# A change to a kernel

A Trainium2 kernel in raw Bass. Each change is traced through the code before it is run; then its result is given, and at the end why.

## The inputs

The reference program's inputs, by name, type and shape:

~~~text
x: float32 [6250, 256]
src: int32 [100000]
dst: int32 [100000]
edge_attr_20: float32 [100000, 20]
L0_gnn_Wf1: float32 [20, 256]
L0_gnn_bf1: float32 [256]
L0_gnn_Wf2: float32 [256, 256]
L0_gnn_bf2: float32 [256]
L0_gnn_Wu1: float32 [256, 256]
L0_gnn_bu1: float32 [256]
L0_gnn_Wu2: float32 [256, 256]
L0_gnn_bu2: float32 [256]
L0_gnn_gamma: float32 [256]
L0_gnn_beta: float32 [256]
L0_mix_Wqkv: float32 [256, 768]
L0_mix_Wproj: float32 [256, 256]
L0_mix_bproj: float32 [256]
L0_mix_ln_g: float32 [256]
L0_mix_ln_b: float32 [256]
L0_mix_Wg1: float32 [256, 64]
L0_mix_bg1: float32 [64]
L0_mix_Wg2: float32 [64, 256]
L0_mix_bg2: float32 [256]
L0_ffn_W_fx: float32 [256, 512]
L0_ffn_b_fx: float32 [512]
L0_ffn_W_x: float32 [256, 512]
L0_ffn_b_x: float32 [512]
L0_ffn_W_slice: float32 [64, 64]
L0_ffn_b_slice: float32 [64]
L0_ffn_W_q: float32 [64, 64]
L0_ffn_W_k: float32 [64, 64]
L0_ffn_W_v: float32 [64, 64]
L0_ffn_W_out: float32 [512, 256]
L0_ffn_b_out: float32 [256]
L0_ffn_temperature: float32 [1, 8, 1, 1]
~~~

## The kernel

This version passes the check below. Parts that the changes do not touch are left out, as marked.

~~~python
from contextlib import ExitStack
import concourse.bass as bass
from concourse import mybir
from concourse.alu_op_type import AluOpType as ALU
F32 = mybir.dt.float32
F32R = mybir.dt.float32r
I32 = mybir.dt.int32
ACT = mybir.ActivationFunctionType
X = mybir.AxisListType.X
ds = bass.ds
P = 128
NODES, C = 6250, 256
CB = C // P
NT = -(-NODES // P)
TAIL = NODES - (NT - 1) * P
NPAD = NT * P
GT = 7
NG = NT // GT
GC = GT * P
HC = GC // 2
EDGES, EF = 100000, 20
ET = 8
EC = ET * P
NCH = 2 * -(-EDGES // (2 * EC))
EPAD = NCH * EC
# ... lines 26 to 31 left out
NW = NCH * WINDOWED
# ... lines 33 to 35 left out
HG = FH * FG
# ... lines 37 to 40 left out
def tail_cols(s, h):
    return max(0, min(HC, NODES - (NG - 1) * GC - h * HC))
def rows_of(t):
    return TAIL if isinstance(t, int) and t == NT - 1 else P
# ... lines 45 to 54 left out
def combine_moments(nc, dve, m, t0, n, step, base):
# ... lines 56 to 58 left out
    nc.vector.tensor_tensor(s, half(1), half(4), ALU.add).then_inc(step, 1)
    nc.vector.tensor_tensor(d, half(1), half(4), ALU.subtract).then_inc(step, 1)
    nc.vector.tensor_tensor(q, half(2), half(5), ALU.add).then_inc(step, 1)
    dve.wait_ge(step, base + 3)
    nc.vector.tensor_scalar(cut(m.mean), s, 0.5, None, ALU.mult).then_inc(step, 1)
    nc.vector.scalar_tensor_tensor(out=d, in0=d, scalar=0.25, in1=d, op0=ALU.mult,
                                   op1=ALU.mult).then_inc(step, 1)
    nc.vector.tensor_scalar(q, q, 1.0 / C, EPS, ALU.mult, ALU.add).then_inc(step, 1)
    dve.wait_ge(step, base + 6)
    nc.vector.tensor_tensor(cut(m.rstd), q, d, ALU.add).then_inc(step, 1)
MOMENT_STEPS = 7
def clear_table(eng, g, k):
    flat = g.sums_dram[k].rearrange("(p r) c -> p (r c)", p=P)
    width = g.zeros.shape[1]
    for n in range(CLEARS):
        eng.dma_start(flat[:, n * width:(n + 1) * width], g.zeros).then_inc(g.table_clear[k], 16)
def first_layernorm(nc, sem, sb, g):
# ... lines 76 to 81 left out
    stats = sem("a_stats")
# ... lines 83 to 85 left out
    rstd_ready = sem("a_rstd_ready")
# ... lines 87 to 97 left out
    with nc.Block() as block:
# ... lines 99 to 120 left out
        def _(act):
            with nc.allow_non_contiguous_dma(reason="bias columns: a few hundred elements"):
# ... lines 123 to 136 left out
        def _(dve):
# ... lines 138 to 143 left out
            def gather_stats(k):
                t0, n = parts[k]
                dve.wait_ge(x_in[k], 16)
                for t in range(t0, t0 + n):
                    nc.vector.bn_stats(m.raw[:, t, :], x[:, t, :]).then_inc(stats, 1)
                dve.wait_ge(stats, t0 + n)
# ... lines 150 to 152 left out
            def normalise(k):
                t0, n = parts[k]
                dve.wait_ge(std_ready, k + 1)
                nc.vector.reciprocal(m.rstd[:, t0:t0 + n], m.rstd[:, t0:t0 + n]).then_inc(rstd_ready, 1)
                dve.wait_ge(rstd_ready, k + 1)
                for t in range(t0, t0 + n):
                    nc.vector.tensor_scalar(xn[:, t, :], x[:, t, :], m.mean[:, t:t + 1],
                                            m.rstd[:, t:t + 1], ALU.subtract, ALU.mult).then_inc(xn_ready, 1)
# ... lines 161 to 177 left out
def mixing_weights(sb, g):
# ... lines 179 to 187 left out
    g.bg2 = sb("bg2", [P, CB], F32)
    g.wf2 = sb("wf2", [P, CB, C], F32)
    g.bf1 = sb("bf1", [P, CB], F32)
    return [
# ... lines 192 to 194 left out
        (g.bg2, as_columns(w["mix_bg2"])), (g.wf2, in_blocks(w["gnn_Wf2"])), (g.bf1, as_columns(w["gnn_bf1"]))]
# ... lines 196 to 211 left out
T_SCORES, K_SCORES = 0, 0
K_FOLD = K_SCORES + 4 * NG
T_GRAM, K_GRAM = T_SCORES + 4 * NG, K_FOLD + 1
T_CTX, K_CTX = T_GRAM + NT, K_GRAM + 4 * NG
# ... lines 216 to 226 stand in the diff
    HE = EC // 2
    PAIRS = ET // 2
    PER = ET // TABLES
# ... lines 230 to 235 left out
    src_f = sb("src_f", [P, NCH * ET], F32)
    to_trash = sb("to_trash", [P, NCH * ET], F32)
    trash_f = sb("trash_f", [P, 1], F32)
    dst_all = sb("dst_all", [P, NCH * ET], I32)
# ... lines 240 to 258 left out
    src_i = summed[0][:].rearrange("p t c -> p (t c)")[:, 0:NCH * ET].bitcast(I32)
    dst_w = gathered[0][:].rearrange("p t c -> p (t c)")[:, 0:NW]
    extremes = sb("extremes", [NCH, 2, WINDOWED], F32)
# ... lines 262 to 302 left out
    xn = sb("xn_stage", [P, GT, C], F32)
    res = sb("res_stage", [P, GT, C], F32)
    turnedT = sb("turnedT", [P, CB, GC], F32)
    ctx_m = sb("ctx_m", [P, CB, P], F32)
# ... lines 307 to 314 stand in the diff
    stage_in = sem("m_stage_in")
    t_made, t_free = sem("m_t_made"), sem("m_t_free")
    k_made, k_free = sem("m_k_made"), sem("m_k_free")
    stats = sem("m_stats")
# ... lines 319 to 321 left out
    rstd_ready = sem("m_rstd_ready")
# ... lines 323 to 325 left out
    gram_made = sem("m_gram_made")
    stage = sem("m_stage")
    x_in = sem("m_x_in")
    xhat_ready = sem("m_xhat_ready")
# ... lines 330 to 343 stand in the diff
            with eng.Fori(1, NG - 1) as s:
                group(k, s, share)
# ... lines 346 to 359 stand in the diff
            def load_stage(s):
                sp.dma_start(xn[:], split_rows(g.xn_dram, s * GT, GT)).then_inc(stage_in, 16)
            def load_window(c):
                if not is_first(c):
# ... lines 364 to 366 left out
                if not is_first(c):
# ... lines 368 to 371 left out
            def chunk(i, p, last, work):
                c = 2 * i + p
                if not is_first(i):
                    sp.wait_ge(same_ready, PAIRS * (c - 1))
                sp.dma_start(src_row[:, p, :],
                             g.src_rows[ds(c, 1), :].to_broadcast([P, EC])).then_inc(row_in[p], 16)
                for h in range(2):
                    if not is_first(c):
                        sp.wait_ge(attr_ready, 2 * (c - 1) + h + 1)
                    for copy in range(3):
                        sp.dma_start(attr[32 * copy:32 * copy + EF, h, :],
                                     g.attr_T[:, ds(c * EC + h * HE, HE)]).then_inc(attr_in[h], 16)
                if is_first(c):
                    sp.wait_ge(win_step, WIN_DONE)
                load_window(c)
# ... lines 387 to 400 stand in the diff
            def load_x(s):
                if not is_first(s):
                    sp.wait_ge(res_out, 16 * s)
                if isinstance(s, int) and s == NG - 1:
                    sp.dma_start(res[:, 0:GT - 1, :], split_rows(g.x_dram, s * GT, GT - 1)).then_inc(x_in, 16)
                    sp.dma_start(res[0:TAIL, GT - 1, :], g.x_dram[(NT - 1) * P:NODES, :]).then_inc(x_in, 16)
# ... lines 407 to 414 stand in the diff
                    load_stage(s + 1)
            sp.dma_start(src_i, g.src_cols).then_inc(cols_in, 16)
            sp.dma_start(dst_all[:], g.dst_cols).then_inc(cols_in, 16)
            sp.wait_ge(cleared, 2)
# ... lines 419 to 425 stand in the diff
        def _(pool):
            def gather(c, p, t):
                if t == 0:
                    pool.wait_ge(idx_ready, c + 1)
                if not (isinstance(c, int) and c < 2):
# ... lines 431 to 444 left out
                    nc.gpsimd.indirect_dma_start(
                        gathered[p][:, ET - WINDOWED + k, :], None, g.xn_dram,
                        bass.IndirectOffsetOnAxis(ap=late_idx[p][:, k:k + 1], axis=0)).then_inc(late_in, 16)
# ... lines 448 to 454 stand in the diff
                    if goes_on and t in AHEAD:
                        gather(c + 2, p, AHEAD[t])
                    if t == 0:
                        pool.wait_ge(out_ready, c + 1)
                    if t % 2 == 0:
                        pool.wait_ge(sum_ready, PAIRS * c + t // 2 + 1)
                    k = t % TABLES
                    if is_first(c) and t < TABLES:
                        pool.wait_ge(g.table_clear[k], 16 * CLEARS)
                    else:
                        pool.wait_ge(added[k], 16 * (PER * c + t // TABLES))
                    pool.sem_inc(passed, 1)
                    nc.gpsimd.indirect_dma_start(
                        g.sums_dram[k], bass.IndirectOffsetOnAxis(ap=out_idx[p][:, t:t + 1], axis=0),
                        summed[p][:, t, :], None, compute_op=ALU.add).then_inc(added[k], 16)
                if goes_on:
                    gather(c + 2, p, AHEAD[ET])
                if not last:
                    late_rows(i + p, 1 - p, narrow)
# ... lines 474 to 480 left out
            with pool.If(is_wide > 0):
                late_rows(0, 0, False)
                along(pool, lambda *a: chunk(False, *a))
            with pool.Else():
                late_rows(0, 0, True)
                along(pool, lambda *a: chunk(True, *a))
            for k in range(TABLES):
                pool.wait_ge(added[k], 16 * PER * NCH)
        @block.tensor
        def _(pe):
            T = nc.tensor
            def hidden(i, p, h):
                c = 2 * i + p
                pe.wait_ge(attr_ready, 2 * c + h + 1)
                for f in range(CB):
                    if not (is_first(c) and h == 0):
# ... lines 497 to 499 left out
            def filt(i, p, j):
# ... lines 501 to 504 left out
                if not (is_first(c) and j < 2):
# ... lines 506 to 513 left out
            def merge(i, p, j):
# ... lines 515 to 517 left out
                if j == 2:
                    if isinstance(c, int) and c == NCH - 1:
# ... lines 520 to 522 left out
                elif not (is_first(c) and j == 0):
# ... lines 524 to 529 left out
            def spread_rows(c):
                pe.wait_ge(spread_ready, c + 1)
                pe.wait_ge(window_in, 16 * WINDOWED * (c + 1))
                if not is_first(c):
# ... lines 534 to 537 left out
            def chunk(i, p, last, work):
                filt(i, p, 0)
                if not is_first(2 * i + p):
                    merge(i + p - 1, 1 - p, 3)
                work(0)
                filt(i, p, 1)
                merge(i, p, 0)
                if not last:
                    hidden(i + p, 1 - p, 0)
                work(1)
                filt(i, p, 2)
                merge(i, p, 1)
                work(2)
                if not last:
                    spread_rows(2 * i + p + 1)
                filt(i, p, 3)
                merge(i, p, 2)
                if not last:
                    hidden(i + p, 1 - p, 1)
                work(3)
# ... lines 558 to 562 left out
            def k_product(s, j):
                h, f = j // CB, j % CB
                for b in range(CB):
                    mm = T.matmul(bankK[:, 0:HC], g.wqkv[:, b, ds(C + f * P, P)],
                                  g.xT[:, b, ds(s * GC + h * HC, HC)], start=b == 0, stop=b == CB - 1)
                mm.then_inc(k_made, 1)
            def scores(s, slot):
                if slot < 4:
                    if slot == 0:
                        pe.wait_ge(stage_in, 16 * (s + 1))
                    pe.wait_ge(t_free, 1 + T_SCORES + 4 * s + slot)
                    tiles = pair_tiles(slot)
                    turn_rows(bankT, xn[:, tiles[0]:tiles[-1] + 1, :], len(tiles)).then_inc(t_made, 1)
                elif 5 <= slot < 9:
                    j = slot - 5
                    pe.wait_ge(t_free, 1 + T_SCORES + 4 * s + 4)
                    pe.wait_ge(k_free, 1 + K_SCORES + 4 * s + j)
                    k_product(s, j)
                if isinstance(s, int) and s == NG - 1 and slot == 10:
                    pe.wait_ge(k_free, 1 + K_FOLD)
                    for b in range(CB):
                        mm = T.matmul(bankK[0:GH, 0:1], g.wg1[:, b, :], g.ln_b[:, b:b + 1],
# ... lines 585 to 603 stand in the diff
                    rows = rows_of(s * GT + t)
                    for b in range(CB):
                        mm = T.matmul(bankG[:, ds(b * C, C)], xn[0:rows, t, ds(b * P, P)], e_node[0:rows, t % 2, :],
                                      start=is_first(s) and t == 0 and b == 0,
                                      stop=isinstance(s, int) and s == NG - 1 and t == GT - 1 and b == CB - 1,
                                      skip_group_check=True)
                    mm.then_inc(gram_made, 1)
            def context():
                pe.wait_ge(stage, 1)
                pe.wait_ge(k_free, 1 + K_CTX)
                for f in range(CB):
                    for b in range(CB):
# ... lines 616 to 621 stand in the diff
                    for f in range(CB):
                        mm = T.matmul(bankT[:, ds(b * C + f * P, P)], g.wq_t[:, f, ds(b * P, P)],
                                      ctx_m[:, f, :], start=True, stop=True)
# ... lines 625 to 630 stand in the diff
                    pe.wait_ge(t_free, 1 + t0 + k)
                    turn_rows(bankT, xhat[:, k % 2, :, :], len(pair_tiles(k))).then_inc(t_made, 1)
                if 5 <= slot < 7:
                    h = slot - 5
                    pe.wait_ge(t_free, 1 + t0 + 4)
                    pe.wait_ge(k_free, 1 + k0 + h)
                    for b in range(CB):
                        mm = T.matmul(bankK[0:GH, 0:HC], g.wg1f[:, b, :], turnedT[:, b, ds(h * HC, HC)],
                                      start=b == 0, stop=b == CB - 1)
                    mm.then_inc(k_made, 1)
                if 7 <= slot < 11:
                    j = slot - 7
                    h, f = j // CB, j % CB
                    pe.wait_ge(k_free, 1 + k0 + 2 + j)
                    T.matmul(bankK[:, 0:HC], g.wg2[:, ds(f * P, P)], hid[:, ds(h * HC, HC)],
                             start=True, stop=True).then_inc(k_made, 1)
                if 8 <= slot < 12:
                    j = slot - 8
                    h, f = j // CB, j % CB
                    pe.wait_ge(t_free, 1 + t0 + 4 + j)
                    for b in range(CB):
                        mm = T.matmul(bankT[:, 0:HC], g.wqm[:, b, ds(f * P, P)],
                                      g.xT[:, b, ds(s * GC + h * HC, HC)], start=b == 0, stop=b == CB - 1)
                    mm.then_inc(t_made, 1)
                if slot >= 12:
                    k = slot - 12
                    pe.wait_ge(t_free, 1 + t0 + 8)
                    pe.wait_ge(k_free, 1 + k0 + 6 + k)
                    for n, t in enumerate(pair_tiles(k)):
                        out = bankK[:, ds(n * C, C)]
                        T.matmul(out, g.ones2[:], g.bproj[:], start=True, stop=False)
                        for f in range(CB):
                            mm = T.matmul(out, gate[:, f, ds(t * P, P)], g.wproj[:, f, :],
                                          start=False, stop=f == CB - 1)
                    mm.then_inc(k_made, 1)
            pe.sem_inc(gram_made, 1)
            pe.wait_ge(win_step, 1)
            for k in range(WINDOWED):
                mm = T.transpose(bankT[0:NCH, ds(k * P, P)], dst_w.rearrange("p (c t) -> p t c", t=WINDOWED)[:, k, :],
                                 g.ident[:])
            mm.then_inc(win_turned, 1)
            pe.wait_ge(wf1_ready, 2)
# ... lines 673 to 679 stand in the diff
            A = nc.scalar
            def silu(i, p, h):
                c = 2 * i + p
                act.wait_ge(hid_made, 2 * c + h + 1)
                if not is_first(c):
                    act.wait_ge(filt_made, PAIRS * (c - 1) + 2 * h + 2)
                for f in range(CB):
                    A.activation(hidT[:, h, f, :], hps[f][:], ACT.Silu, bias=g.bf1[:, f:f + 1]).then_inc(hid_ready, 1)
            def copy_sums(i, p, j):
                c = 2 * i + p
                act.wait_ge(sum_made, PAIRS * c + j + 1)
                if not is_first(i):
                    for k in range(TABLES):
                        act.wait_ge(added[k], 16 * PER * (c - 1))
                A.activation(summed[p][:, ds(2 * j, 2), :], sps[:].rearrange("p (t c) -> p t c", c=C),
                             ACT.Copy).then_inc(sum_ready, 1)
            def high_attr(i, p, h):
                c = 2 * i + p
                act.wait_ge(attr_in[h], 48 * (c + 1))
                if not is_first(c):
                    act.wait_ge(hid_made, 2 * (c - 1) + h + 1)
                A.activation(attr_parts[:, h, :], attr[:, h, :], ACT.Copy).then_inc(attr_rounded, 1)
            def high_half(i, p, j):
                c = 2 * i + p
                act.wait_ge(msg_ready, PAIRS * c + j + 1)
                A.activation(msg_high[:, j % 2, :, :], msg[:, j % 2, :, :], ACT.Copy).then_inc(high_ready, 1)
            def copy_rows(c, p):
                act.wait_ge(spread_made, c + 1)
                if not (isinstance(c, int) and c < 2):
                    act.wait_ge(msg_ready, PAIRS * (c - 1))
                A.activation(gathered[p][:, ds(ET - WINDOWED, WINDOWED), :],
                             sps[:].rearrange("p (t c) -> p t c", c=C), ACT.Copy).then_inc(spread_out, 1)
            def chunk(i, p, last, work):
                if not is_first(2 * i + p):
                    copy_sums(i + p - 1, 1 - p, 3)
                if not last:
                    high_attr(i + p, 1 - p, 0)
                high_half(i, p, 0)
                work(0)
                copy_sums(i, p, 0)
                high_half(i, p, 1)
                if not last:
                    silu(i + p, 1 - p, 0)
                work(1)
                copy_sums(i, p, 1)
                if not last:
                    high_attr(i + p, 1 - p, 1)
                high_half(i, p, 2)
                work(2)
                if not last:
                    copy_rows(2 * i + p + 1, 1 - p)
                copy_sums(i, p, 2)
                high_half(i, p, 3)
                if not last:
                    silu(i + p, 1 - p, 1)
                work(3)
            def copy_turned(dst, c0, n):
                A.activation(dst[:, :, ds(c0, n * P)].rearrange("p f (t n) -> p f t n", n=P),
                             bankT[:, 0:n * C].rearrange("p (t f n) -> p f t n", f=CB, n=P),
                             ACT.Copy).then_inc(t_free, 1)
            def scores(s, slot):
                if slot < 4:
                    act.wait_ge(t_made, T_SCORES + 4 * s + slot + 1)
                    copy_turned(g.xT, s * GC + slot * 2 * P, len(pair_tiles(slot)))
                if isinstance(s, int) and s == NG - 1 and slot == 14:
# ... lines 745 to 756 stand in the diff
            def output(s, slot):
                t0, k0 = T_OUT + T_OUT_PER * s, K_OUT + K_OUT_PER * s
                if 1 <= slot < 5:
                    k = slot - 1
                    act.wait_ge(t_made, t0 + k + 1)
                    act.wait_ge(k_made, k0 - K_OUT_PER + 2)
                    copy_turned(turnedT, k * 2 * P, len(pair_tiles(k)))
                if 5 <= slot < 7:
                    h = slot - 5
                    act.wait_ge(k_made, k0 + h + 1)
                    A.activation(hid[:, ds(h * HC, HC)], bankK[0:GH, 0:HC], ACT.Gelu,
                                 bias=g.bg1f[:, 0:1]).then_inc(k_free, 1)
                if 7 <= slot < 11:
# ... lines 770 to 779 stand in the diff
            act.wait_ge(ends_out, 16)
            act.dma_start(ends_all.rearrange("p k n -> p (k n)"),
                         g.ends_dram.rearrange("(a k) n -> a (k n)", a=1).to_broadcast([P, 2 * NW])).then_inc(ends_in, 16)
            high_attr(0, 0, 0)
            high_attr(0, 0, 1)
            for k in range(1, TABLES):
                clear_table(act, g, k)
# ... lines 787 to 793 stand in the diff
            V = nc.vector
            def low_attr(i, p, h):
                c = 2 * i + p
# ... lines 797 to 804 left out
            def indicate(c):
                dve.wait_ge(dst_row_in, 16 * (c + 1))
                if not is_first(c):
# ... lines 808 to 817 left out
            def equal(i, p, t):
                c = 2 * i + p
                if t == 0:
                    dve.wait_ge(row_in[p], 16 * i + 16)
                    if not is_first(i):
# ... lines 823 to 826 left out
                op = V.scalar_tensor_tensor(out=rank_scr[:, t, :], in0=row, scalar=col, in1=g.earlier[:],
                                            op0=ALU.is_equal, op1=ALU.mult, accum_out=rank[:, t:t + 1])
                if t % 2:
                    op.then_inc(same_ready, 1)
            def out_rows(i, p):
                c = 2 * i + p
                dve.wait_ge(same_ready, PAIRS * c + PAIRS)
                V.scalar_tensor_tensor(out=redirect[:], in0=rank[:], scalar=0.0, in1=to_trash[:, ds(c * ET, ET)],
                                       op0=ALU.is_gt, op1=ALU.mult).then_inc(redirected, 1)
                dve.wait_ge(redirected, c + 1)
                if not is_first(i):
                    for k in range(TABLES):
                        dve.wait_ge(added[k], 16 * PER * (c - 1))
                V.tensor_tensor(out_idx[p][:], redirect[:], src_f[:, ds(c * ET, ET)], ALU.add).then_inc(out_ready, 1)
            def message(i, p, j):
# ... lines 842 to 849 left out
                if not (is_first(c) and j < 2):
                    dve.wait_ge(sum_made, PAIRS * c + j - 1)
                V.tensor_tensor(msg[:, j % 2, :, :], fps[j % 2][:].rearrange("p (t c) -> p t c", c=C),
                                gathered[p][:, ds(2 * j, 2), :], ALU.mult).then_inc(msg_ready, 1)
            def chunk(i, p, last, work):
                for j in range(PAIRS):
                    message(i, p, j)
                    if not last:
                        equal(i + p, 1 - p, 2 * j)
                        if j % 2 == 0:
                            low_attr(i + p, 1 - p, j // 2)
                    low_half(i, p, j)
                    if not last:
# ... lines 863 to 869 stand in the diff
                            late_columns(i + 1, p)
                    work(j)
                if not last:
                    out_rows(i + p, 1 - p)
            def scores(s, slot):
                if slot < 4:
                    if slot == 0:
                        dve.wait_ge(stage_in, 16 * (s + 1))
                    for t in pair_tiles(slot):
                        V.bn_stats(m.raw[:, s * GT + t, :], xn[:, t, :]).then_inc(stats, 1)
                if 5 <= slot < 9:
                    j = slot - 5
                    h, f = j // CB, j % CB
                    n = tail_cols(s, h) if isinstance(s, int) and s == NG - 1 else HC
                    dve.wait_ge(k_made, K_SCORES + 4 * s + j + 1)
                    V.tensor_reduce(g.k_max[:, f, ds(2 * s + h, 1)], bankK[:, 0:n], X, ALU.max).then_inc(k_free, 1)
                if not (isinstance(s, int) and s == NG - 1):
                    return
                if slot == 9:
                    dve.wait_ge(k_free, 1 + 4 * NG)
# ... lines 890 to 892 left out
                if slot == 10:
                    dve.wait_ge(k_made, K_FOLD + 1)
                    V.tensor_tensor(g.bg1f[:], bankK[0:GH, 0:1], g.bg1[:], ALU.add).then_inc(k_free, 1)
                    for b in range(CB):
                        V.tensor_scalar(g.wg1f[:, b, :], g.wg1[:, b, :], g.ln_g[:, b:b + 1], None,
                                        ALU.mult).then_inc(folded, 1)
# ... lines 899 to 903 left out
                if slot == 13:
                    dve.wait_ge(stats, NT)
                    combine_moments(nc, dve, m, 0, NT, step, 0)
                    dve.wait_ge(step, MOMENT_STEPS)
                    dve.sem_inc(var_ready, 1)
# ... lines 909 to 916 stand in the diff
                    V.tensor_copy(e_node[0:rows, t % 2, :], bankT[0:rows, 0:C]).then_inc(node_ready, 1)
                    dve.wait_ge(node_ready, GT * s + t + 1)
                    dve.sem_inc(t_free, 1)
            def context():
                dve.wait_ge(std_ready, 1)
                V.reciprocal(m.rstd[:], m.rstd[:]).then_inc(rstd_ready, 1)
                dve.wait_ge(gram_made, 1 + NT)
                V.tensor_copy(gramT.rearrange("p b n -> p (b n)"), bankG[:]).then_inc(stage, 1)
                dve.wait_ge(k_free, 1 + K_CTX)
                V.tensor_reduce(g.k_tot[:], g.k_sum[:], X, ALU.add).then_inc(stage, 1)
                dve.wait_ge(stage, 2)
                V.reciprocal(g.k_inv[:], g.k_tot[:]).then_inc(stage, 1)
                dve.wait_ge(stage, 3)
                dve.wait_ge(folded, CB + 1 + P // MD)
                dve.wait_ge(k_made, K_CTX + 1)
                for f in range(CB):
                    V.scalar_tensor_tensor(out=ctx_m[:, f, :], in0=bankK[:, ds(f * P, P)],
                                           scalar=g.k_inv[:, f:f + 1], in1=g.head_mask[:],
# ... lines 935 to 946 stand in the diff
                    before = t0 + slot - 1 if slot >= 2 else t0 - T_OUT_PER + slot + 3
                    dve.wait_ge(t_made, before)
                    for n, t in enumerate(pair_tiles(slot)):
                        op = V.tensor_scalar(xhat[:, slot % 2, n, :], xn[:, t, :], m.mean[:, ds(s * GT + t, 1)],
                                             m.rstd[:, ds(s * GT + t, 1)], ALU.subtract, ALU.mult)
                    op.then_inc(xhat_ready, 1)
                if 4 <= slot < 8:
                    k = slot - 4
                    if k == 0:
                        dve.wait_ge(x_in, 16 * (s + 1) + (16 if isinstance(s, int) and s == NG - 1 else 0))
                    tiles = pair_tiles(k)
                    here = slice(tiles[0], tiles[-1] + 1)
                    V.tensor_tensor(res[:, here, :], res[:, here, :], xn[:, here, :], ALU.add).then_inc(presum_ready, 1)
                if 8 <= slot < 12:
                    j = slot - 8
                    h, f = j // CB, j % CB
# ... lines 963 to 970 stand in the diff
                    here = slice(tiles[0], tiles[-1] + 1)
                    dve.wait_ge(presum_ready, 4 * s + k + 1)
                    dve.wait_ge(k_made, k0 + 6 + k + 1)
                    V.tensor_tensor(res[:, here, :], bankK[:, 0:len(tiles) * C].rearrange("p (t c) -> p t c", c=C),
                                    res[:, here, :], ALU.add).then_inc(res_ready, 1)
                    dve.wait_ge(res_ready, 4 * s + k + 1)
                    dve.sem_inc(k_free, 1)
# ... lines 978 to 984 stand in the diff
            for p in range(2):
                dst_columns(0, p)
                late_columns(0, p)
# ... lines 988 to 990 left out
            V.tensor_scalar(to_trash[:], src_f[:], trash_f[:, 0:1], -1.0, ALU.subtract, ALU.mult).then_inc(cols_ready, 1)
            dve.wait_ge(cols_ready, 3)
            dve.wait_ge(win_turned, 1)
            turned = bankT[0:NCH, 0:WINDOWED * P].rearrange("c (t e) -> c t e", e=P)
# ... lines 995 to 1010 left out
            V.tensor_scalar(window_row[:], ends_all[:, 0, :], trash_f[:, 0:1], float(-TRASH), ALU.add,
                            ALU.add).then_inc(win_step, 1)
            dve.wait_ge(win_step, 8)
            V.tensor_scalar(wide_i[:], widest[:], float(P), None, ALU.is_ge).then_inc(win_step, 1)
            indicate(0)
# ... lines 1016 to 1022 stand in the diff
    w_slice = sb("w_slice", [FD, FG], F32)
    b_x = sb("b_x", [FD, FH], F32)
# ... lines 1025 to 1027 left out
    bias = sb("slice_bias", [1, HG], F32)
# ... lines 1029 to 1050 left out
    stats = sem("u_stats")
# ... lines 1052 to 1055 left out
    part = [[sb(f"part{p}{k}", [P, GT, C], F32) for k in range(TABLES)] for p in range(2)]
# ... lines 1057 to 1059 left out
    raw = sb("bn_raw", [P, CB, 2 * NG, 6], F32)
    mv = sb("bn_mv", [P, CB, 2], F32)
    sd = sb("bn_sd", [P, CB], F32)
    scale = sb("bn_scale", [P, CB], F32)
# ... lines 1064 to 1071 left out
    with nc.Block() as block:
        @block.sync
        def _(sp):
            for s in range(NG):
                if s >= 2:
                    sp.wait_ge(turned, 4 * (s - 1))
                for k in range(TABLES):
                    sp.dma_start(part[s % 2][k][:], split_rows(g.sums_dram[k], s * GT, GT)).then_inc(parts_in[s % 2], 16)
            sp.dma_start(g.res[:], split_rows(g.res_dram, 0, NT)).then_inc(res_in, 16)
        @block.tensor
        def _(pe):
            pe.wait_ge(weights_in, 16 * len(weights))
            for s in range(NG):
                pe.wait_ge(agg_ready, s + 1)
                for k in range(4):
                    if 4 * s + k >= 2:
                        pe.wait_ge(turn_copied, 4 * s + k - 1)
                    for t in range(2 * k, min(2 * k + 2, GT)):
# ... lines 1090 to 1094 left out
                for w, src, bank, made, ready in ((g.wu1, aggT, ups, hid_made, hid_ready),
# ... lines 1096 to 1098 left out
                    for j in range(4):
# ... lines 1100 to 1102 left out
                        for b in range(CB):
                            mm = nc.tensor.matmul(bank[f][:, 0:HC], w[:, b, ds(f * P, P)], src[:, b, ds(h * HC, HC)],
# ... lines 1105 to 1107 left out
            pe.wait_ge(turn_copied, 4 * NG)
            pe.wait_ge(hid_ready, 4 * NG)
# ... lines 1110 to 1117 left out
            nc.tensor.matmul(g.ps[3][0:BIAS_ROWS, :], ends[:], bias[:], start=True, stop=True).then_inc(folded, 1)
            for s in range(NG):
                pe.wait_ge(norm_ready, CB * (s + 1))
                for k in range(4):
                    if 4 * s + k >= 2:
                        pe.wait_ge(back_ready, 4 * s + k - 1)
                    for t in range(2 * k, min(2 * k + 2, GT)):
# ... lines 1125 to 1129 left out
        def _(act):
            with nc.allow_non_contiguous_dma(reason="bias columns: a few hundred elements"):
# ... lines 1132 to 1140 left out
            for s in range(NG):
# ... lines 1142 to 1150 left out
                for j in range(4):
# ... lines 1152 to 1155 left out
                    nc.scalar.activation(hidT[:, f, ds(h * HC, HC)], ups[f][:, 0:HC], ACT.Silu,
                                         bias=g.bu1[:, f:f + 1]).then_inc(hid_ready, 1)
# ... lines 1158 to 1160 left out
            for s in range(NG):
                for f in range(CB):
                    cols = hT[:, f, ds(s * GC, GC)]
                    nc.scalar.activation(cols, cols, ACT.Identity, bias=shift[:, f:f + 1],
                                         scale=scale[:, f:f + 1]).then_inc(norm_ready, 1)
# ... lines 1166 to 1168 left out
        def _(dve):
            def fold_slices():
                dve.wait_ge(fold, 5)
                dve.wait_ge(folded, 1)
                nc.vector.tensor_tensor(heads(bias[:]), heads(g.ps[2][0:1, :]),
                                        b_slice[:].unsqueeze(1).to_broadcast([1, FH, FG]), ALU.add).then_inc(fold, 1)
                dve.wait_ge(fold, 6)
                nc.vector.tensor_tensor(heads(bias[:]), heads(bias[:]), wide(inv_temp[0:1, :], 1),
                                        ALU.mult).then_inc(fold, 1)
                for b in range(CB):
                    nc.vector.tensor_tensor(heads(w_logit[:, b, :]), heads(g.ps[b][:]), wide(inv_temp[:], P),
                                            ALU.mult).then_inc(logit_w, 1)
# ... lines 1181 to 1192 left out
            def gather_sums(s):
                dve.wait_ge(parts_in[s % 2], 32 * (s // 2 + 1))
                a, b = part[s % 2]
                nc.vector.tensor_tensor(a[:], a[:], b[:], ALU.add).then_inc(agg_ready, 1)
# ... lines 1197 to 1206 left out
            for s in range(NG):
                if s + 1 < NG:
                    gather_sums(s + 1)
                for j in range(4):
                    h, f = j // CB, j % CB
                    dve.wait_ge(h_made, 4 * s + j + 1)
                    nc.vector.tensor_scalar(hT[:, f, ds(s * GC + h * HC, HC)], hps[f][:, 0:HC],
                                            g.bu2[:, f:f + 1], None, ALU.add).then_inc(h_ready, 1)
                    dve.wait_ge(h_ready, 4 * s + j + 1)
                    n = HC if s < NG - 1 else tail_cols(s, h)
                    nc.vector.bn_stats(raw[:, f, 2 * s + h, :],
                                       hT[:, f, ds(s * GC + h * HC, n)]).then_inc(stats, 1)
            dve.wait_ge(stats, 4 * NG)
# ... lines 1220 to 1222 left out
            nc.vector.tensor_scalar(sd[:], mv[:, :, 1], EPS, None, ALU.add).then_inc(chain, 1)
# ... lines 1224 to 1227 left out
            nc.vector.tensor_tensor(scale[:], g.gamma[:], sd[:], ALU.mult).then_inc(chain, 1)
            dve.wait_ge(chain, 6)
            nc.vector.tensor_tensor(shift[:], mv[:, :, 0], scale[:], ALU.mult).then_inc(chain, 1)
# ... lines 1231 to 1233 left out
            for s in range(NG):
                for k in range(4):
                    n = 2 if k < 3 else 1
                    dve.wait_ge(back_made, 4 * s + k + 1)
                    here = g.res[:, ds(s * GT + 2 * k, n), :]
                    nc.vector.tensor_tensor(here, bps[k % 2][:, 0:n * C].rearrange("p (t c) -> p t c", c=C),
                                            here, ALU.add).then_inc(back_ready, 1)
                    dve.wait_ge(back_ready, 4 * s + k + 1)
                    for t in range(s * GT + 2 * k, s * GT + 2 * k + n):
# ... lines 1243 to 1247 left out
def slice_tokens(nc, sem, sb, g):
# ... lines 1249 to 1285 left out
    def is_known(t, bound):
        return isinstance(t, int) and t < bound
# ... lines 1288 to 1298 left out
    with nc.Block() as block:
# ... lines 1300 to 1352 left out
        def _(act):
            A = nc.scalar
            def copy_xT(t, r):
                act.wait_ge(turned, t + 1)
                A.activation(xTh[r % 2][:], blocks(tps[:, 0:C]), ACT.Copy).then_inc(xT_high, 1)
            def expo(t, r):
                act.wait_ge(shifted, t + 1)
                A.activation(ex[r][:], ex[r][:], ACT.Exp).then_inc(exp_ready, 1)
# ... lines 1361 to 1364 left out
            def round_both(t, r):
# ... lines 1366 to 1368 left out
                A.activation(x2h[r % 2][:], x2[r][:], ACT.Copy).then_inc(x_high, 1)
                act.wait_ge(w_ready, t + 1)
                for k in range(2):
                    cols = ds(k * HG // 2, HG // 2)
                    A.activation(wh[r % 2][:, cols], ex[r][:, cols], ACT.Copy).then_inc(w_high, 1)
# ... lines 1374 to 1387 left out
        def _(pool):
            G = nc.gpsimd
            def low_halves(t, r):
                pool.wait_ge(x_high, t + 1)
                G.tensor_tensor(x2l[r % 2][:], x2[r][:], x2h[r % 2][:].bitcast(F32), ALU.subtract).then_inc(x_low, 1)
                for k in range(2):
                    cols = ds(k * HG // 2, HG // 2)
# ... lines 1395 to 1403 left out
        def _(dve):
            V = nc.vector
            def normalise(t, r):
                if not is_known(t, RING):
                    dve.wait_ge(x_low, t - RING + 1)
                V.tensor_scalar(x2[r][:, 0:C], g.res[:, t, :], m.mean[:, ds(t, 1)], m.rstd[:, ds(t, 1)],
                                ALU.subtract, ALU.mult).then_inc(x2_ready, 1)
# ... lines 1411 to 1414 left out
            def shift(t, r):
# ... lines 1416 to 1418 left out
                V.tensor_tensor(heads(ex[r][:]), heads(lps[r % 2][:]), wide(neg_max[r % 2][:]),
                                ALU.add).then_inc(shifted, 1)
            def divide(t, r):
                dve.wait_ge(exp_ready, t + 1)
                V.tensor_reduce(tot[r % 2][:], heads(ex[r][:]), X, ALU.add).then_inc(sum_ready, 1)
# ... lines 1424 to 1426 left out
                V.tensor_tensor(heads(ex[r][:]), heads(ex[r][:]), wide(tot[r % 2][:]), ALU.mult).then_inc(w_ready, 1)
# ... lines 1428 to 1444 left out
def slice_attention(nc, sem, sb, g):
# ... lines 1446 to 1472 left out
    with nc.Block() as block:
# ... lines 1474 to 1481 left out
        def _(dve):
            V = nc.vector
            for q in range(HGB):
                V.tensor_scalar(norm[:, q, 0:1], acc[q][:, C:C + 1], EPS, None, ALU.add).then_inc(vec, 1)
# ... lines 1486 to 1488 left out
            for q in range(HGB):
                V.tensor_scalar(tok[:, q, :], acc[q][:, 0:XW], norm[:, q, 1:2], None, ALU.mult).then_inc(vec, 1)
# ... lines 1491 to 1503 left out
            V.tensor_tensor(heads(at[:]), heads(g.ps[7][0:FG, :]), wide(neg[:]), ALU.add).then_inc(vec, 1)
            dve.wait_ge(expo, 1)
            V.tensor_reduce(tot[:], heads(at[:]), X, ALU.add).then_inc(vec, 1)
# ... lines 1507 to 1509 left out
            V.tensor_tensor(heads(at[:]), heads(at[:]), wide(tot[:]), ALU.mult).then_inc(vec, 1)
# ... lines 1511 to 1518 left out
        def _(act):
            act.wait_ge(vec, 18)
            nc.scalar.activation(at[:], at[:], ACT.Exp, scale=float(FD) ** -0.5).then_inc(expo, 1)
# ... lines 1522 to 1563 left out
def slice_output(nc, sem, sb, g):
# ... lines 1565 to 1575 left out
    with nc.Block() as block:
# ... lines 1577 to 1599 left out
        def _(dve):
# ... lines 1601 to 1609 left out
            def add(k):
# ... lines 1611 to 1613 left out
                nc.vector.tensor_tensor(here, yps[k % 8][:, 0:n * C].rearrange("p (t c) -> p t c", c=C), here,
                                        ALU.add).then_inc(ready, 1)
# ... lines 1616 to 1635 left out
        def sem(name):
            return ctx.enter_context(nc.semaphore(name))
        def sb(name, shape, dt):
            return ctx.enter_context(nc.sbuf_tensor(name, shape, dt))
# ... lines 1640 to 1716 left out
~~~

## The check

Each version is built for the chip and then run in the instruction-level simulator with its race detector on. The run must end, and the outputs must be finite and agree with the reference within bounds. A version can fail by a data race, a semaphore race, a deadlock, NaN or inf, wrong values, a read of memory that it has not written, or a refusal by the build. The simulator fills memory that was never written with NaN and refuses most reads of bytes that still belong to an earlier tile.

## Change 1, to the kernel above

~~~diff
--- before.py
+++ after.py
@@ -216,11 +216,15 @@
 T_OUT, K_OUT = T_CTX + 1, K_CTX + 1
 T_OUT_PER, K_OUT_PER = 8, 10
 SLOTS = 16
-PASS_CHUNKS = (2, 4, 6)
-PASS_START = (0, NG, 3 * NG)
-PASSES_END = 6 * NG
+EXP_SLOTS = (1, 2, 5, 6)
+GRAM_SLOT = 7
+PASS_CHUNKS = (4, 4, 6)
+PASS_START = (0, 2 * NG, 4 * NG)
+assert 7 * NG == NCH // 2
 def is_first(v):
     return isinstance(v, int) and v == 0
+def is_known(v, value):
+    return isinstance(v, int) and v == value
 def pair_tiles(k):
     return range(2 * k, min(2 * k + 2, GT))
 def messages_and_attention(nc, sem, sb, g):
@@ -307,8 +311,6 @@
     xhat = sb("xhat", [P, 2, 2, C], F32)
     e_node, gramT = xhat[:, 0, :, :], xhat[:, 1, :, :]
     hid = sb("hid", [GH, GC], F32)
-    half_bg2 = sb("half_bg2", [P, CB], F32)
-    half_ready = sem("m_half_ready")
     gate = g.gate
     bankT, bankK, bankG = g.ps[5], g.ps[6], g.ps[7]
     m = g.mom
@@ -330,14 +332,15 @@
     presum_ready = sem("m_presum_ready")
     res_ready = sem("m_res_ready")
     res_out = sem("m_res_out")
-    def along(eng, chunk, scores=None, gram=None, context=None, output=None):
+    def along(eng, chunk, scores=None, gram=None, output=None):
         def group(k, s, share):
             places = 4 * PASS_CHUNKS[k]
             def step(place):
                 for slot in range(-(-SLOTS * place // places), -(-SLOTS * (place + 1) // places)):
                     share(s, slot)
             for n in range(PASS_CHUNKS[k]):
-                chunk(PASS_START[k] + PASS_CHUNKS[k] // 2 * s + n // 2, n % 2, False,
+                i = PASS_START[k] + PASS_CHUNKS[k] // 2 * s + n // 2
+                chunk(i, n % 2, is_known(i, NCH // 2 - 1) and n % 2 == 1,
                       (lambda q: step(4 * n + q)) if share else (lambda q: None))
         def groups(k, share):
             group(k, 0, share)
@@ -346,14 +349,7 @@
             group(k, NG - 1, share)
         groups(0, scores)
         groups(1, gram)
-        if context:
-            context()
         groups(2, output)
-        with eng.Fori(PASSES_END, NCH // 2 - 1) as i:
-            chunk(i, 0, False, lambda q: None)
-            chunk(i, 1, False, lambda q: None)
-        chunk(NCH // 2 - 1, 0, False, lambda q: None)
-        chunk(NCH // 2 - 1, 1, True, lambda q: None)
     with nc.Block() as block:
         @block.sync
         def _(sp):
@@ -387,14 +383,18 @@
                 for q in range(PAIRS):
                     work(q)
             def scores(s, slot):
-                if slot == 12:
+                if slot == 12 and not is_known(s, NG - 1):
                     sp.wait_ge(t_made, T_SCORES + 4 * s + 4)
                     sp.wait_ge(stats, GT * s + GT)
-                    load_stage(0 if isinstance(s, int) and s == NG - 1 else s + 1)
+                    load_stage(s + 1)
             def gram(s, slot):
-                if slot == 12:
-                    sp.wait_ge(gram_made, 1 + GT * s + GT)
-                    load_stage(0 if isinstance(s, int) and s == NG - 1 else s + 1)
+                if slot == 0:
+                    if is_first(s):
+                        sp.wait_ge(t_made, T_SCORES + 4 * NG)
+                        sp.wait_ge(stats, NT)
+                    else:
+                        sp.wait_ge(gram_made, 1 + GT * s)
+                    load_stage(s)
             def store_res(s):
                 sp.wait_ge(res_ready, 4 * s + 4)
                 sp.dma_start(split_rows(g.res_dram, s * GT, GT), res[:]).then_inc(res_out, 16)
@@ -407,8 +407,12 @@
                 else:
                     sp.dma_start(res[:], split_rows(g.x_dram, s * GT, GT)).then_inc(x_in, 16)
             def output(s, slot):
-                if slot == 4 and not is_first(s):
-                    store_res(s - 1)
+                if slot == 0 and is_first(s):
+                    sp.wait_ge(gram_made, 1 + NT)
+                    load_stage(0)
+                if slot == 4:
+                    if not is_first(s):
+                        store_res(s - 1)
                     load_x(s)
                 if slot == 12 and not (isinstance(s, int) and s == NG - 1):
                     sp.wait_ge(presum_ready, 4 * s + 4)
@@ -419,7 +423,7 @@
             for copy in range(3):
                 sp.dma_start(wf1_raw[32 * copy:32 * copy + EF, :], g.w["gnn_Wf1"]).then_inc(wf1_in, 16)
             load_stage(0)
-            along(sp, chunk, scores, gram, lambda: load_x(0), output)
+            along(sp, chunk, scores, gram, output)
             store_res(NG - 1)
             sp.wait_ge(res_out, 16 * NG)
         @block.gpsimd
@@ -448,7 +452,7 @@
             REST, AHEAD = {0: 3, 1: 4, 3: 5}, {5: 0, 7: 1, ET: 2}
             def chunk(narrow, i, p, last, work):
                 c = 2 * i + p
-                goes_on = not (isinstance(i, int) and i == NCH // 2 - 1)
+                goes_on = not (is_known(i, NCH // 2 - 1))
                 for t in range(ET):
                     if not last and t in REST:
                         gather(c + 1, 1 - p, REST[t])
@@ -585,19 +589,20 @@
                                       start=b == 0, stop=b == CB - 1)
                     mm.then_inc(k_made, 1)
             def gram(s, slot):
-                if slot < 4:
-                    pe.wait_ge(k_free, 1 + K_GRAM + 4 * s + slot)
-                    k_product(s, slot)
-                if 4 <= slot < 4 + GT:
-                    t = slot - 4
+                if slot in EXP_SLOTS:
+                    j = EXP_SLOTS.index(slot)
+                    pe.wait_ge(k_free, 1 + K_GRAM + 4 * s + j)
+                    k_product(s, j)
+                if GRAM_SLOT <= slot < GRAM_SLOT + GT:
+                    t = slot - GRAM_SLOT
                     pe.wait_ge(k_free, 1 + K_GRAM + 4 * s + 4)
                     pe.wait_ge(t_free, 1 + T_GRAM + GT * s + t)
                     rows = rows_of(s * GT + t)
                     for f in range(CB):
                         mm = T.transpose(bankT[0:rows, ds(f * P, P)], turnedT[:, f, ds(t * P, rows)], g.ident[:])
                     mm.then_inc(t_made, 1)
-                if 5 <= slot < 5 + GT:
-                    t = slot - 5
+                if GRAM_SLOT < slot <= GRAM_SLOT + GT:
+                    t = slot - GRAM_SLOT - 1
                     if t == 0:
                         pe.wait_ge(stage_in, 16 * (NG + s + 1))
                     pe.wait_ge(node_ready, GT * s + t + 1)
@@ -616,6 +621,7 @@
                         mm = T.matmul(bankK[:, ds(f * P, P)], gramT[:, b, ds(f * P, P)],
                                       g.wqkv[:, b, ds(2 * C + f * P, P)], start=b == 0, stop=b == CB - 1)
                 mm.then_inc(k_made, 1)
+            def queries():
                 pe.wait_ge(k_free, 1 + K_OUT)
                 pe.wait_ge(t_free, 1 + T_CTX)
                 for b in range(CB):
@@ -625,6 +631,10 @@
                 mm.then_inc(t_made, 1)
             def output(s, slot):
                 t0, k0 = T_OUT + T_OUT_PER * s, K_OUT + K_OUT_PER * s
+                if is_first(s) and slot == 0:
+                    context()
+                if is_first(s) and slot == 1:
+                    queries()
                 if 1 <= slot < 5:
                     k = slot - 1
                     pe.wait_ge(xhat_ready, 4 * s + k + 1)
@@ -673,7 +683,7 @@
             hidden(0, 0, 0)
             hidden(0, 0, 1)
             spread_rows(0)
-            along(pe, chunk, scores, gram, context, output)
+            along(pe, chunk, scores, gram, output)
             merge(NCH // 2 - 1, 1, 3)
         @block.scalar
         def _(act):
@@ -745,12 +755,13 @@
                     act.wait_ge(var_ready, 1)
                     A.activation(m.rstd[:], m.rstd[:], ACT.Sqrt).then_inc(std_ready, 1)
             def gram(s, slot):
-                if slot < 4:
-                    h, f = slot // CB, slot % CB
+                if slot in EXP_SLOTS:
+                    j = EXP_SLOTS.index(slot)
+                    h, f = j // CB, j % CB
                     n = tail_cols(s, h) if isinstance(s, int) and s == NG - 1 else HC
                     if is_first(s):
                         act.wait_ge(maxed, CB)
-                    act.wait_ge(k_made, K_GRAM + 4 * s + slot + 1)
+                    act.wait_ge(k_made, K_GRAM + 4 * s + j + 1)
                     act.wait_ge(t_made, T_GRAM + GT * s)
                     A.activation(turnedT[:, f, ds(h * HC, n)], bankK[:, 0:n], ACT.Exp, bias=g.neg_k_max[:, f:f + 1],
                                  accum_out=g.k_sum[:, f, ds(2 * s + h, 1)]).then_inc(k_free, 1)
@@ -770,10 +781,8 @@
                     j = slot - 7
                     h, f = j // CB, j % CB
                     act.wait_ge(k_made, k0 + 2 + j + 1)
-                    if is_first(s) and j == 0:
-                        act.wait_ge(half_ready, 1)
-                    A.activation(gate[:, f, ds(h * HC, HC)], bankK[:, 0:HC], ACT.Tanh, scale=0.5,
-                                 bias=half_bg2[:, f:f + 1]).then_inc(k_free, 1)
+                    A.activation(gate[:, f, ds(h * HC, HC)], bankK[:, 0:HC], ACT.Sigmoid,
+                                 bias=g.bg2[:, f:f + 1]).then_inc(k_free, 1)
             act.wait_ge(win_step, WIN_ENDS)
             with nc.allow_non_contiguous_dma(reason="four hundred numbers"):
                 act.dma_start(g.ends_dram.rearrange("k (c t) -> c k t", t=WINDOWED), extremes[:]).then_inc(ends_out, 16)
@@ -787,7 +796,7 @@
             silu(0, 0, 0)
             silu(0, 0, 1)
             copy_rows(0, 0)
-            along(act, chunk, scores, gram, None, output)
+            along(act, chunk, scores, gram, output)
             copy_sums(NCH // 2 - 1, 1, 3)
         @block.vector
         def _(dve):
@@ -863,7 +872,7 @@
                         equal(i + p, 1 - p, 2 * j + 1)
                         if j == 0:
                             indicate(2 * i + p + 1)
-                    if not (isinstance(i, int) and i == NCH // 2 - 1):
+                    if not (is_known(i, NCH // 2 - 1)):
                         if j == 2:
                             dst_columns(i + 1, p)
                         if j == 3:
@@ -909,8 +918,8 @@
             def gram(s, slot):
                 if is_first(s) and slot == 0:
                     dve.wait_ge(std_ready, 1)
-                if 4 <= slot < 4 + GT:
-                    t = slot - 4
+                if GRAM_SLOT <= slot < GRAM_SLOT + GT:
+                    t = slot - GRAM_SLOT
                     rows = rows_of(s * GT + t)
                     dve.wait_ge(t_made, T_GRAM + GT * s + t + 1)
                     dve.wait_ge(gram_made, 1 + GT * s + max(t - 1, 0))
@@ -935,12 +944,16 @@
                                            op0=ALU.mult, op1=ALU.mult).then_inc(stage, 1)
                 dve.wait_ge(stage, 3 + CB)
                 dve.sem_inc(k_free, 1)
+                dve.wait_ge(rstd_ready, 1)
+            def queries():
                 dve.wait_ge(t_made, T_CTX + 1)
-                V.tensor_scalar(g.wqm[:], bankT[:].rearrange("p (b n) -> p b n", b=CB), 0.5, None,
-                                ALU.mult).then_inc(t_free, 1)
-                dve.wait_ge(rstd_ready, 1)
+                V.tensor_copy(g.wqm[:], bankT[:].rearrange("p (b n) -> p b n", b=CB)).then_inc(t_free, 1)
             def output(s, slot):
                 t0, k0 = T_OUT + T_OUT_PER * s, K_OUT + K_OUT_PER * s
+                if is_first(s) and slot == 0:
+                    context()
+                if is_first(s) and slot == 1:
+                    queries()
                 if slot < 4:
                     if slot == 0:
                         dve.wait_ge(stage_in, 16 * (2 * NG + s + 1))
@@ -963,8 +976,7 @@
                     dve.wait_ge(t_made, t0 + 4 + j + 1)
                     dve.wait_ge(k_free, 1 + k0 + 2 + j + 1)
                     cols = gate[:, f, ds(h * HC, HC)]
-                    V.scalar_tensor_tensor(out=cols, in0=cols, scalar=1.0, in1=bankT[:, 0:HC], op0=ALU.add,
-                                           op1=ALU.mult).then_inc(t_free, 1)
+                    V.tensor_tensor(cols, bankT[:, 0:HC], cols, ALU.mult).then_inc(t_free, 1)
                 if slot >= 12:
                     k = slot - 12
                     tiles = pair_tiles(k)
@@ -978,7 +990,6 @@
             dve.sem_inc(t_free, 1)
             dve.sem_inc(k_free, 1)
             V.memset(wf1_raw[:], 0.0).then_inc(cleared, 1)
-            V.tensor_scalar(half_bg2[:], g.bg2[:], 0.5, None, ALU.mult).then_inc(half_ready, 1)
             dve.wait_ge(cols_in, 32)
             V.tensor_copy(dst_w.rearrange("p (c t) -> p c t", t=WINDOWED),
                           dst_all[:].rearrange("p (c t) -> p c t", t=ET)[:, :, ET - WINDOWED:ET]).then_inc(win_step, 1)
@@ -1016,7 +1027,7 @@
             for t in range(ET):
                 equal(0, 0, t)
             out_rows(0, 0)
-            along(dve, chunk, scores, gram, context, output)
+            along(dve, chunk, scores, gram, output)
 def update_nodes(nc, sem, sb, g):
     w = g.w
     wx_t = sb("wx_t", [FD, FH, C], F32)
~~~

### Trace

**1. Hunks in order.**
- Constants: `PASS_CHUNKS` becomes (4, 4, 6), `PASS_START` (0, 2·NG, 4·NG); `EXP_SLOTS`, `GRAM_SLOT` and `is_known` are new.
- `half_bg2` and `half_ready` go.
- `along` loses `context` and its tail loop; `last` is computed inside `group`.
- sync: stage loads move to gram slot 0 and output slot 0 (`xn`, `stage_in`); `load_x(0)` moves to slot 4 (`res`, `x_in`).
- gpsimd: `goes_on` is reworded.
- tensor: gram slots are renumbered (bankK, bankT, bankG); `context` is split into `context` and `queries` at output slots 0 and 1.
- scalar: exp slots change; the gate becomes Sigmoid with `g.bg2`.
- vector: gram slots, the split, `tensor_copy` to `g.wqm`, `tensor_tensor` on the gate, and removal of the halving op.

**2. Chunk coverage.** NT = 49, NG = 7, NCH = 2·49 = 98. Pass 0 gives i = 2s + n//2, 0..13. Pass 1 gives 14 + 2s + n//2, 14..27. Pass 2 gives 28 + 3s + n//2, 28..48. At s = 6, n = 5, i = 48 is a Python int and `last` is True. n = 4 gives i = 48, p = 0, not last. Inside the `Fori` s is at most 5, so i is at most 45 and no symbolic i needs the end treatment. `merge` tests c == NCH - 1 on an int, 97. Every chunk runs once, with the same flags as the removed tail gave.

**3. Slot spread.** Passes 0 and 1 have 16 places, so slot = place. Pass 2 has 24 places: slot 0 at place 0, slot 1 at place 1, slot 4 at place 6, slot 7 at place 10, slot 12 at place 18, slot 15 at place 22. Each slot occurs once per group.

**4. Stage load counts.** The initial load plus scores s = 0..5 make 7 loads, value 112. Gram adds 7, and PE waits `16 * (NG + s + 1)`: 128 at s = 0, 224 at s = 6. Output slot 0 adds one (240), matching DVE's `16 * (2 * NG + s + 1)` at s = 0; slot 12 adds six more, 336, matching s = 6.

**5. Can a load overwrite `xn` that is still read?** Gram s = 0 waits `t_made` 28 and `stats` 49: all transposes and statistics. Gram s waits `gram_made` 1 + 7s; the 1 is `pe.sem_inc(gram_made, 1)`. At s = 3 that is 22, so products of groups 0..2 are done. Output waits 50. Each such value implies that the previous load was already observed through `stage_in`, so two loads never share a wait. Closed.

**6. Can the sync queue deadlock?** Engines in chunk c need attr and source rows of c+1 (`equal(i + p, 1 - p, ...)`, `hidden(i + p, 1 - p, 0)`), which sync issues only in its own chunk c+1. So a sync wait in chunk c must rest on engine work of chunk c-1 or earlier, or on work of chunk c that needs no load of c+1.
- Gram slot 0 waits for PE slot 14 of the previous group, in its fourth chunk, c-1. Sync has already issued the loads of chunk c, since `work(q)` follows them. Closed.
- Output slot 0 waits 1 + NT, PE gram slot 14, again chunk c-1.
- Scores slot 12 (fourth chunk) waits for slot 3 (first chunk).
- Output slot 4 (second chunk) waits for DVE slot 15 of the previous group; slot 12 (fifth chunk) waits for slot 7 (third chunk).
None reaches into its own chunk.

**7. Gram exps.** PE slots 1, 2, 5, 6 wait `k_free` 1 + K_GRAM + 4s + j; ACT uses the same slots and increments once each. PE slot 2 in work(2) needs ACT slot 1 in work(1). ACT first runs `copy_sums(i, p, 0)`, `high_half(i, p, 1)` and `silu(next, 0)`, fed by merge 0, filt 1 and hidden(next, 0), all before PE work(1). Slot 7 waits for the fourth exp in slot 6. At s = 0 the base holds: the fold's `k_free` gives 1 + K_FOLD + 1 = 1 + K_GRAM. `turnedT` is rewritten after `t_made` T_GRAM + 7s, so earlier transposes are through.

**8. Gram tiles.** PE transposes t at slot 7+t and multiplies t at 8+t, last at 14. DVE copies t at 7+t after `gram_made` 1 + 7s + max(t-1, 0). t = 2 at slot 9 needs product 0, issued at slot 8; t = 6 at slot 13 needs product 4, slot 12. PE slot 8 wants `t_free` after t = 0, from DVE work(3) of the preceding chunk; that needs filt 3, spread and merge 2, all issued by PE before its work(3). At s = 6 the tail is 106 rows: exps cover 448 + 426 = 874 columns, and tile 6 reads 768..873. All written.

**9. Context inside slot 0.** Does DVE wait for PE while PE waits for DVE? DVE waits `gram_made` 50 (previous group), copies `gramT` and raises `stage` to 1. PE waits `stage` 1 and `k_free` 1 + K_CTX, multiplies, raises `k_made` to K_CTX + 1. DVE makes `ctx_m` and raises `k_free` to 1 + K_OUT. Before work(0) DVE needs filt 0 and the next chunk's loads; step 6 leaves sync free. No cycle.

**10. Aliases of `xhat`.** `e_node` is `xhat[:, 0]` and `gramT` is `xhat[:, 1]`. DVE slot 0 writes half 0 after `gram_made` 50, past the last reader of `e_node`. Slot 1 writes half 1 after `dve.wait_ge(k_made, K_CTX + 1)`, which closes PE's reads of `gramT`. `rstd_ready` is waited at the end of `context`, before the first `xhat` op reads `m.rstd`.

**11. Queries.** PE slot 1 waits `k_free` 1 + K_OUT and `t_free` 1 + T_CTX, writes bankT, raises `t_made` to T_CTX + 1. DVE copies to `g.wqm` and raises `t_free` to 1 + T_OUT, exactly what PE's first `turn_rows` awaits. That one also needs `xhat_ready` 1, made in DVE slot 0. ACT's first copy waits t0 + 1, not the queries' count. `g.wqm` is first read at slot 8 behind later `t_free` values.

**12. Gate arithmetic.** Before: (tanh(z/2) + 1)·q/2. After: sigmoid(z)·q, with the 0.5 dropped both from `wqm` and from scale and bias. These are equal. `tensor_tensor` has one PSUM input, within the Trainium skill's PSUM limit of one for VectorE. It waits for the Sigmoid's `k_free` count 1 + k0 + 2 + j + 1.

**13. Who writes `g.bg2` for ACT?** It is in the list from `mixing_weights`, immediately before `g.bf1`. The load and wait lines are omitted, but the previous version's DVE read it with no printed local wait, and ACT reads `g.bf1` from the same list in `silu`. No remaining line names `half_ready`. The Sigmoid table changes load cost, not operand rules.

**14. `res` and `load_x(0)`.** It is issued at sync slot 4, read at DVE slot 4 after `x_in` 16. For s = 1 the store waits `res_ready` 4 and the next load waits `res_out` 16. The last store follows `along`. Closed.

**15. Weighing.** Counts, aliases and ordering close. The riskiest new access is DVE's `xhat` write over `gramT` in slot 1 while the context product might still read it; `dve.wait_ge(k_made, K_CTX + 1)` closes it. What remains uncertain is the dtype of `gate` and omitted setup lines. The forecast is a pass.

Verdict before the run: it passes the check (chance of passing: 85 in 100).

### Result

The version passed the check.

## Why change 1 passed

A near version deadlocked:

~~~text
DeadlockException: Deadlock detected!
simulate(): machine quiescent with 5 timeline(s) still parked — deadlock:
  Core 0: SP waits for PE, PE waits for DVE, DVE waits for SP.
  The program has branches, so an instruction said to be still to come may never run.
  Core 0: SP is stuck at I-1164 (DMACopy, kernel.py:357): m_gram_made (Sem176) is 6 and must be >= 8. PE I-11834 (Matmult, kernel.py:604) would add 1, but comes 12 instructions after I-11818, where PE is stuck; 15 more instructions would add to it.
[cut]
~~~

From that version to this one:

~~~diff
--- before.py
+++ after.py
@@ -384,12 +384,16 @@
                     work(q)
             def scores(s, slot):
-                if slot == 12:
+                if slot == 12 and not is_known(s, NG - 1):
                     sp.wait_ge(t_made, T_SCORES + 4 * s + 4)
                     sp.wait_ge(stats, GT * s + GT)
-                    load_stage(0 if isinstance(s, int) and s == NG - 1 else s + 1)
+                    load_stage(s + 1)
             def gram(s, slot):
-                if slot == 15:
-                    sp.wait_ge(gram_made, 1 + GT * s + GT)
-                    load_stage(0 if isinstance(s, int) and s == NG - 1 else s + 1)
+                if slot == 0:
+                    if is_first(s):
+                        sp.wait_ge(t_made, T_SCORES + 4 * NG)
+                        sp.wait_ge(stats, NT)
+                    else:
+                        sp.wait_ge(gram_made, 1 + GT * s)
+                    load_stage(s)
             def store_res(s):
                 sp.wait_ge(res_ready, 4 * s + 4)
@@ -404,4 +408,7 @@
                     sp.dma_start(res[:], split_rows(g.x_dram, s * GT, GT)).then_inc(x_in, 16)
             def output(s, slot):
+                if slot == 0 and is_first(s):
+                    sp.wait_ge(gram_made, 1 + NT)
+                    load_stage(0)
                 if slot == 4:
                     if not is_first(s):
~~~

The near version broke at the sync queue. It issues each chunk's source rows and attributes and also the stage loads, in one order. In chunk c the Vector engine runs `equal(i + p, 1 - p, 2 * j)` before `work(0)`, and needs the rows that sync sends in chunk c+1. So a sync wait in chunk c may rest only on engine work from chunk c-1 or earlier, or on work of chunk c that needs no load of chunk c+1. The code gives that rule.

The near version waited at gram slot 15 for `1 + GT * s + GT`, which is 8 at s = 0. The last product is in PE slot 14, in the same fourth chunk. Sync parked there and the next rows never went out. The Vector engine likely stopped in `equal` before its slot 12, so tile 5's `e_node` was not made. PE had finished products 0 to 4, so `m_gram_made` stood at 1 + 5 = 6. The message shows 6, 8 and the ring SP, PE, DVE; the exact PE and DVE waits are not named.

Here `sp.wait_ge(gram_made, 1 + GT * s)` stands at slot 0 of the next group, one chunk after PE slot 14. Output slot 0 does the same with `1 + NT`. At gram s = 0, `t_made` and `stats` rest on finished scores slots.

On a chip. No chip run of this version is shown, and a pass in the simulator leaves that open.

The trace in hindsight. The forecast was right. Step 6 decided it: it derived that a sync wait in chunk c must rest on work of chunk c-1 or earlier, or on work of chunk c that needs no load of c+1, and placed PE slot 14 one chunk before gram slot 0. The near run shows the ring that forms when that distance is zero. Step 4's totals of 112, 224, 240 and 336 recount correctly, as do the slot places in step 3. One detail of step 13 is false: `g.bg2` does not stand immediately before `g.bf1` in the list from `mixing_weights`, since `(g.wf2, in_blocks(w["gnn_Wf2"]))` stands between them. All three are in the same list, so the step's conclusion does not depend on it. Step 13 rested partly on left-out weight loads and waits, and step 15 left the `gate` dtype open; the pass settles both for the simulator. Step 15 named the `xhat` write over `gramT` as riskiest; the near run shows the sync wait to be at least as fragile.

To carry over. When a wait is moved on a queue that also issues the next chunk's inputs, find the chunk of the work it waits for, and check that this work needs no load the same queue issues after the wait.
